# A change to a kernel

A Trainium2 kernel in raw Bass. Each change is traced through the code before it is run; then its result is given, and at the end why.

## The inputs

From the reference program:

~~~python
kernel_name = 'mk_sandwich_d1_jaxref_r8_60c4e7'
~~~

The reference program's inputs, by name, type and shape:

~~~text
L0_attn_x: float32 [2, 1024, 128]
L0_attn_Wq: float32 [128, 1024]
L0_attn_Wk: float32 [128, 1024]
L0_attn_Wv: float32 [128, 1024]
L0_attn_Wo: float32 [1024, 128]
L0_attn_bo: float32 [128]
L0_attn_rel_pos_bias: float32 [16, 128]
L0_ffn_Wfc_s: float32 [128, 512]
L0_ffn_bfc_s: float32 [512]
L0_ffn_Wproj_s: float32 [512, 128]
L0_ffn_bproj_s: float32 [128]
L0_ffn_Wr: float32 [128, 8]
L0_ffn_Wfc: float32 [8, 128, 512]
L0_ffn_bfc: float32 [8, 512]
L0_ffn_Wproj: float32 [8, 512, 128]
L0_ffn_bproj: float32 [8, 128]
~~~

## The kernel

This version passes the check below. Parts that the changes do not touch are left out, as marked.

~~~python
from contextlib import ExitStack
import concourse.bass as bass
from concourse import mybir
def transformer_block(
    nc: bass.Bass,
    x: bass.AP,
    Wq: bass.AP,
    Wk: bass.AP,
    Wv: bass.AP,
    Wo: bass.AP,
    bo: bass.AP,
    rel_pos_bias: bass.AP,
    Wfc_s: bass.AP,
    bfc_s: bass.AP,
    Wproj_s: bass.AP,
    bproj_s: bass.AP,
    Wr: bass.AP,
    Wfc: bass.AP,
    bfc: bass.AP,
    Wproj: bass.AP,
    bproj: bass.AP,
    out: bass.AP,
):
    f32 = mybir.dt.float32
    f32r = mybir.dt.float32r
    ALU = mybir.AluOpType
    ACT = mybir.ActivationFunctionType
    AX = mybir.AxisListType.X
    P = 128
    B, T, D = x.shape
    H, R = rel_pos_bias.shape
    HD = Wq.shape[1]
    DH = HD // H
    NB = B * T // P
    QB = T // P
    S = B * QB
    CH = 4
    W = CH * P
    NC = QB // CH
    E = Wr.shape[1]
    NE = E + 1
    HID = Wfc_s.shape[1]
    HB = HID // P
    NCH = NB // CH
    EPS = 1e-5
    MASKED = 1e30
    SCALE = -1.0 / DH
    assert (P, D, R, DH, B, NC) == (128, 128, 128, 64, 2, 2)
    LAG = 3
    GROUPS = [1 if i < CH else 2 for i in range(QB)]
    G_UNIT = sum(GROUPS)
    G_HEAD = B * G_UNIT
    def group_of(s, g):
        return (s // QB) * G_UNIT + sum(GROUPS[: s % QB]) + g
    PV_SLOT = {}
    WO_SLOT = {}
    for _b in range(B):
        PV_SLOT[QB * _b + QB] = (_b, 0, 0, CH)
        WO_SLOT[QB * _b + QB + 1] = (_b, 0)
        PV_SLOT[QB * _b + QB + 3] = (_b, 1, 0, 3)
        PV_SLOT[QB * _b + QB + 4] = (_b, 1, 3, QB)
        WO_SLOT[QB * _b + QB + 6] = (_b, 1)
    QK_SLOT = {2: (0, 1, 0), 5: (0, 1, 1), QB + 2: (1, 0, 0), QB + 5: (1, 0, 1)}
    TAIL = max(WO_SLOT) + 1
    SHARED_ORDER = sorted([*QK_SLOT, *[s % S for s in WO_SLOT]])
    N_SHARED = len(SHARED_ORDER)
    def shared_index(h, s, last):
        k = SHARED_ORDER.index(s)
        if isinstance(h, int) and h == 0:
            return NC + k - sum(t - S < s for t in WO_SLOT if t >= S)
        skipped = sum(t < s for t in QK_SLOT if t >= QB) if last else 0
        return h * N_SHARED + k - skipped
    N_TURN = H * 2 * P // W
    v_dram = nc.dram_tensor("v_scratch", (B * T, HD), f32, kind="Internal").ap()
    bias_dram = nc.dram_tensor("bias_scratch", (H, 3 * P), f32, kind="Internal").ap()
    ctx = ExitStack()
    with ctx:
        def sb(name, shape, dt=f32):
            return ctx.enter_context(nc.sbuf_tensor(name, shape, dt))
        def pb(name, shape):
            return ctx.enter_context(nc.psum_tensor(name, shape, f32))
        def sem(name):
            return ctx.enter_context(nc.semaphore(name))
        x_sb = sb("x_sb", [P, NB, D])
        normed = sb("normed", [P, NB, D])
        acc = sb("acc", [P, NB, D])
        nT_hi = sb("nT_hi", [P, B * T], f32r)
        nT_lo = sb("nT_lo", [P, B * T], f32r)
        wqk = sb("wqk", [P, H, 2 * DH])
# ... lines 90 to 92 left out
        wo = sb("wo", [P, H, D])
# ... lines 94 to 96 left out
        bias_all = sb("bias_all", [P, H, 2 * P])
        bias_b = [sb(f"bias_{b}", [P, 2 * P]) for b in range(B)]
        q_hl = [sb(f"q_hl{b}", [P, T], f32r) for b in range(B)]
        k_hl = [sb(f"k_hl{b}", [P, 2, T], f32r) for b in range(B)]
        v_raw = [sb(f"v_raw{b}", [P, QB, DH]) for b in range(B)]
        v_hl = [sb(f"v_hl{b}", [P, QB, 2 * DH], f32r) for b in range(B)]
        probs = [sb(f"probs{r}", [P, T]) for r in range(4)]
        pT_hi = [sb(f"pT_hi{c}", [P, CH * (c + 1), W], f32r) for c in range(NC)]
        pT_lo = [sb(f"pT_lo{c}", [P, CH * (c + 1), W], f32r) for c in range(NC)]
        oT = [sb(f"oT{c}", [P, W]) for c in range(NC)]
        far_min = sb("far_min", [P, S])
        row_min = sb("row_min", [P, S])
        row_sum = sb("row_sum", [P, S])
        row_inv = sb("row_inv", [P, S])
        ident = sb("ident", [P, P])
# ... lines 112 to 135 left out
        top = [sb(f"top{i}", [P, NB]) for i in range(2)]
        first = sb("first", [P, NB])
        gate = sb("gate", [P, NB, NE])
        gate_T = sb("gate_T", [NE, B * T])
        score_ps = [pb(f"score_ps{r}", [P, T]) for r in range(2)]
        trans_ps = [pb(f"trans_ps{r}", [P, W]) for r in range(2)]
        out_ps = pb("out_ps", [P, W])
        shared_ps = pb("shared_ps", [P, W])
# ... lines 144 to 152 left out
        bias_turn_psum = sem("bias_turn_psum")
        bias_turned = sem("bias_turned")
# ... lines 155 to 157 left out
        wqk_scaled = sem("wqk_scaled")
# ... lines 159 to 172 left out
        bias_ready = sem("bias_ready")
        v_loaded = [sem(f"v_loaded{b}") for b in range(B)]
        v_hi_done = sem("v_hi_done")
        v_ready = sem("v_ready")
        qk_psum = sem("qk_psum")
        qk_hi = sem("qk_hi")
        k_lo = sem("k_lo")
        k_copied = [sem(f"k_copied{b}") for b in range(B)]
        scores_ready = sem("scores_ready")
        far_ready = sem("far_ready")
        min_ready = sem("min_ready")
        probs_ready = sem("probs_ready")
        pT_psum = sem("pT_psum")
        pT_hi_ready = sem("pT_hi_ready")
        pT_ready = sem("pT_ready")
        inv_ready = sem("inv_ready")
        oT_psum = sem("oT_psum")
        oT_ready = sem("oT_ready")
        wo_psum = sem("wo_psum")
        shared_free = sem("shared_free")
        moe_w_loaded = [sem(f"moe_w_loaded{i}") for i in range(2)]
        wfc_hi_done = sem("wfc_hi_done")
        wfc_ready = sem("wfc_ready")
# ... lines 196 to 215 left out
        def _(sp):
# ... lines 217 to 230 left out
            for t in range(NB):
                sp.wait_ge(v_evac_act, t + 1)
                sp.wait_ge(v_evac_dve, t + 1)
                sp.dma_start(v_dram[t * P:(t + 1) * P, :], probs[t % 4][:]).then_inc(v_stored[t % 4], 16)
            def load_v(h, b):
                src = bass.AP(v_dram.tensor, h * DH + b * T * HD, [[HD, P], [P * HD, QB], [1, DH]])
                sp.dma_start(v_raw[b][:], src).then_inc(v_loaded[b], 16)
            def copy_k(h, b):
                sp.wait_ge(k_lo, h * 2 * B + 2 * b + 2)
                sp.dma_start(k_hl[b][0:DH, :, :].bitcast(f32), k_hl[b][DH:P, :, :].bitcast(f32))\
                  .then_inc(k_copied[b], 16)
            def head(h, last=False):
                if not (isinstance(h, int) and h == 0):
                    sp.wait_ge(v_ready, h * B)
                load_v(h, 1)
                copy_k(h, 1)
                if not last:
                    sp.wait_ge(v_ready, h * B + 1)
                    load_v(h + 1, 0)
                    copy_k(h + 1, 0)
            copy_k(0, 0)
            for r in range(4):
                sp.wait_ge(v_stored[r], 16 * (NB // 4))
            load_v(0, 0)
            head(0)
# ... lines 256 to 258 left out
            def load_expert(i, wf, wp):
                sp.dma_start(wfc_raw[i][:], wf).then_inc(moe_w_loaded[i], 16)
                sp.dma_start(wproj[i][:], wp).then_inc(moe_w_loaded[i], 16)
            load_expert(0, Wfc_s, Wproj_s.rearrange("(k p) n -> p k n", p=P))
            load_expert(1, Wfc[0, :, :], Wproj[0, :, :].rearrange("(k p) n -> p k n", p=P))
            def expert_src(e):
                return (bass.AP(Wfc.tensor, (e - 1) * (D * HID), [[HID, P], [1, HID]]),
                        bass.AP(Wproj.tensor, (e - 1) * (D * HID), [[D, P], [P * D, HB], [1, D]]))
            def reload(e, i):
                sp.wait_ge(moe_psum, (e - 1) * NCH)
                load_expert(i, *expert_src(e))
# ... lines 270 to 279 left out
        def _(pool):
            own = [0]
            def then_wait(ins):
                own[0] += 1
                ins.then_inc(pool_done, 1)
                pool.wait_ge(pool_done, own[0])
# ... lines 286 to 301 left out
            def split_wqk(h):
                pool.sem_inc(pool_passed, 1)
                pool.tensor_copy(wqk_hi[:], wqk[:, h, :]).then_inc(wqk_hi_done, 1)
                pool.wait_ge(wqk_hi_done, h + 1)
                pool.sem_inc(pool_passed, 1)
                pool.tensor_tensor(wqk_lo[:], wqk[:, h, :], wqk_hi[:], ALU.subtract).then_inc(wqk_ready, 1)
            def take_bias(h, b):
                pool.sem_inc(pool_passed, 1)
                pool.tensor_copy(bias_b[b][:], bias_all[:, h, :]).then_inc(bias_ready, 1)
            for c in range(NC):
                for part in (pT_hi, pT_lo):
                    zero = part[c][:, CH * c + CH - 1, (CH - 2) * P:(CH - 1) * P]
                    pool.tensor_scalar(zero, ident[:], 0.0, None, ALU.mult).then_inc(zeros_ready, 1)
            def split_v(h, b):
                n = h * B + b
                pool.wait_ge(v_loaded[b], h * 16 + 16)
                pool.sem_inc(pool_passed, 1)
                pool.tensor_copy(v_hl[b][:, :, 0:DH], v_raw[b][:]).then_inc(v_hi_done, 1)
                pool.wait_ge(v_hi_done, n + 1)
                pool.tensor_tensor(v_hl[b][:, :, DH:2 * DH], v_raw[b][:], v_hl[b][:, :, 0:DH],
                                   ALU.subtract).then_inc(v_ready, 1)
            def head(h, last=False):
                zero = isinstance(h, int) and h == 0
                if not zero:
                    pool.wait_ge(min_ready, h * S)
                take_bias(h, 1)
                if not zero:
                    pool.wait_ge(oT_psum, h * (B * NC))
                split_v(h, 1)
                if last:
                    return
                pool.wait_ge(qk_psum, h * (2 * B) + 2 * B)
                split_wqk(h + 1)
                pool.wait_ge(min_ready, h * S + QB)
                take_bias(h + 1, 0)
                pool.wait_ge(oT_psum, h * (B * NC) + NC)
                split_v(h + 1, 0)
            pool.wait_ge(wqk_scaled, 1)
            pool.wait_ge(bias_turned, N_TURN)
            split_wqk(0)
            take_bias(0, 0)
            split_v(0, 0)
            head(0)
            with pool.Fori(1, H - 1) as h:
                head(h)
            head(H - 1, last=True)
            pool.wait_ge(small_loaded, 16 * 7)
            then_wait(pool.tensor_copy(wr_hi[:], wr[:]))
            pool.tensor_tensor(wr_lo[:], wr[:], wr_hi[:], ALU.subtract).then_inc(wr_ready, 1)
            def split_wfc(e, i):
                pool.wait_ge(moe_w_loaded[i], (e - i) * 16 + 32)
                pool.sem_inc(pool_passed, 1)
                pool.tensor_copy(wfc_hi[i], wfc_raw[i][:]).then_inc(wfc_hi_done, 1)
                pool.wait_ge(wfc_hi_done, e + 1)
                pool.tensor_tensor(wfc_lo[i], wfc_raw[i][:], wfc_hi[i], ALU.subtract).then_inc(wfc_ready, 1)
            pool.wait_ge(oT_psum, H * B * NC)
            split_wfc(0, 0)
            split_wfc(1, 1)
            def resplit(e, i):
                pool.wait_ge(fc_psum, (e - 1) * (NCH * HB))
                split_wfc(e, i)
# ... lines 363 to 367 left out
        def _(act):
            act.wait_ge(var_ready, 1)
            act.activation(std[:], var_eps[:], ACT.Sqrt).then_inc(std_ready, 1)
            def nT_evac(n):
                for c in range(NCH):
                    act.wait_ge(nT_psum, n * NCH + c + 1)
                    act.activation(nT_hi[:, c * W:(c + 1) * W], trans_ps[c % 2][:], ACT.Copy)\
                       .then_inc(nT_hi_ready, 1)
# ... lines 376 to 386 left out
            def exp(h, s):
                n = P * (s % QB + 1)
                act.wait_ge(min_ready, h * S + s + 1)
                act.activation(probs[s % 4][:, 0:n], score_ps[s % 2][:, 0:n], ACT.Exp,
                               bias=row_min[:, s:s + 1], scale=-1.0,
                               accum_out=row_sum[:, s:s + 1]).then_inc(probs_ready, 1)
            def split_hi(h, s):
                b, i = divmod(s, QB)
                c, q = divmod(i, CH)
                u = h * (B * NC) + b * NC + c
                if q == 0 and not (isinstance(u, int) and u < NC):
                    act.wait_ge(oT_psum, u - (NC - 1))
                for g in range(GROUPS[i]):
                    k = group_of(s, g)
                    m = min(CH, i + 1 - CH * g)
                    act.wait_ge(pT_psum, h * G_HEAD + k + 1)
                    act.activation(pT_hi[c][:, CH * g:CH * g + m, q * P:(q + 1) * P],
                                   trans_ps[k % 2][:, 0:m * P].rearrange("p (m q) -> p m q", q=P),
                                   ACT.Copy).then_inc(pT_hi_ready, 1)
            def copy_oT(h, b, c, j0, j1):
                if j1 < CH * (c + 1):
                    return
                act.wait_ge(oT_psum, h * (B * NC) + b * NC + c + 1)
                act.activation(oT[c][:], out_ps[:], ACT.Copy).then_inc(oT_ready, 1)
            def split_qk_hi(h, b, half):
                act.wait_ge(qk_psum, h * (2 * B) + 2 * b + half + 1)
                if not (isinstance(h, int) and h == 0):
                    act.wait_ge(scores_ready, h * S + QB * b + QB - S)
                cols = slice(half * W, (half + 1) * W)
                act.activation(q_hl[b][0:DH, cols], shared_ps[0:DH, :], ACT.Copy)
                act.activation(k_hl[b][DH:P, 0, cols], shared_ps[DH:P, :], ACT.Copy).then_inc(qk_hi, 1)
            def slot(h, s, carried, last):
                if s >= LAG:
                    split_hi(h, s - LAG)
                elif carried:
                    split_hi(h - 1, s - LAG + S)
                if s < S:
                    exp(h, s)
                if s in PV_SLOT:
                    copy_oT(h, *PV_SLOT[s])
                if carried and s + S in PV_SLOT:
                    copy_oT(h - 1, *PV_SLOT[s + S])
                if s in QK_SLOT:
                    nxt, b, half = QK_SLOT[s]
                    if not (nxt and last):
                        split_qk_hi(h + nxt, b, half)
# ... lines 433 to 455 left out
            def gelu(e, c, i):
                for k in range(HB):
                    act.wait_ge(fc_psum, e * (NCH * HB) + c * HB + k + 1)
                    if k == 0 and not (isinstance(e, int) and e == 0 and c < 2):
                        act.wait_ge(moe_psum, e * NCH + c - 1)
                    act.sem_inc(act_passed, 1)
                    act.activation(hidden[c % 2][k // 2][:, (k % 2) * W:(k % 2 + 1) * W], banks[k],
                                   ACT.Gelu_apprx_tanh, bias=bfc_cols[:, bass.ds(e * HB + k, 1)]).then_inc(hidden_ready, 1)
# ... lines 464 to 475 left out
        def _(dve):
            own = [0]
            def then_wait(ins):
                own[0] += 1
                ins.then_inc(dve_done, 1)
                dve.wait_ge(dve_done, own[0])
# ... lines 482 to 486 left out
            def moments(src, lo, hi):
                for t in range(lo, hi):
                    last = dve.bn_stats(stats[:, t, :], src[:, t, :])
                then_wait(last)
                for t in range(lo, hi):
                    last = dve.bn_aggr(mv[:, t, :], stats[:, t, :])
                then_wait(last)
                dve.tensor_scalar(var_eps[:, lo:hi], mv[:, lo:hi, 1], EPS, None, ALU.add).then_inc(var_ready, 1)
            def inverse_std(n, lo, hi):
                r, v, t = rstd[:, lo:hi], var_eps[:, lo:hi], newton[:, lo:hi]
                dve.wait_ge(std_ready, n)
                then_wait(dve.reciprocal(r, std[:, lo:hi]))
                then_wait(dve.tensor_tensor(t, r, r, ALU.mult))
                then_wait(dve.tensor_tensor(t, t, v, ALU.mult))
                then_wait(dve.tensor_scalar(t, t, -0.5, 1.5, ALU.mult, ALU.add))
                then_wait(dve.tensor_tensor(r, r, t, ALU.mult))
            def normalise(dst, src, lo, hi, each=None):
                for t in range(lo, hi):
                    last = dve.tensor_scalar(dst[:, t, :], src[:, t, :], mv[:, t, 0:1], rstd[:, t:t + 1],
                                             ALU.subtract, ALU.mult)
                    if each is not None:
                        last.then_inc(each, 1)
                return last
            def nT_evac(n):
                for c in range(NCH):
                    dve.wait_ge(nT_hi_ready, n * NCH + c + 1)
                    dve.tensor_tensor(nT_lo[:, c * W:(c + 1) * W], trans_ps[c % 2][:],
                                      nT_hi[:, c * W:(c + 1) * W], ALU.subtract).then_inc(nT_ready, 1)
# ... lines 515 to 518 left out
            dve.wait_ge(attn_w_loaded, 16 * 5)
            dve.tensor_scalar(wqk[:, :, 0:DH], wqk[:, :, 0:DH], SCALE, None, ALU.mult).then_inc(wqk_scaled, 1)
            nT_evac(0)
            for t in range(NB):
                dve.wait_ge(v_psum, 2 * t + 2)
                if t >= 4:
                    dve.wait_ge(v_stored[t % 4], 16 * (t // 4))
                dve.tensor_copy(probs[t % 4][:, W:2 * W], banks[(2 * t + 1) % 4]).then_inc(v_evac_dve, 1)
            for t in range(NB):
                last = dve.tensor_copy(acc[:, t, :], bo_rows[:])
            then_wait(last)
            def row_minimum(h, s):
                b, i = divmod(s, QB)
                ps = score_ps[s % 2]
                n, near = P * (i + 1), min(2 * P, P * (i + 1))
                dve.wait_ge(scores_ready, h * S + s + 1)
                if i == 0:
                    dve.wait_ge(bias_ready, h * B + b + 1)
                start = 3e38
                if i >= 2:
                    dve.tensor_reduce(far_min[:, s:s + 1], ps[:, 0:n - near], AX, ALU.min)\
                       .then_inc(far_ready, 1)
                    dve.wait_ge(far_ready, h * (B * (QB - 2)) + b * (QB - 2) + i - 1)
                    start = far_min[:, s:s + 1]
                dve.sem_inc(dve_passed, 1)
                dve.tensor_tensor_reduce(out=ps[:, n - near:n], in0=ps[:, n - near:n],
                                         in1=bias_b[b][:, 2 * P - near:2 * P], scale=1.0, scalar=start,
                                         op0=ALU.add, op1=ALU.min,
                                         accum_out=row_min[:, s:s + 1]).then_inc(min_ready, 1)
            def split_lo(h, s):
                b, i = divmod(s, QB)
                c, q = divmod(i, CH)
                for g in range(GROUPS[i]):
                    k = group_of(s, g)
                    m = min(CH, i + 1 - CH * g)
                    dst = (slice(None), slice(CH * g, CH * g + m), slice(q * P, (q + 1) * P))
                    dve.wait_ge(pT_hi_ready, h * G_HEAD + k + 1)
                    dve.tensor_tensor(pT_lo[c][dst], trans_ps[k % 2][:, 0:m * P].rearrange("p (m q) -> p m q", q=P),
                                      pT_hi[c][dst], ALU.subtract).then_inc(pT_ready, 1)
            def invert_sums(h, b, c, j0, j1):
                if j0 > 0:
                    return
                s = QB * b + CH * c
                dve.wait_ge(probs_ready, h * S + s + CH)
                dve.reciprocal(row_inv[:, s:s + CH], row_sum[:, s:s + CH]).then_inc(inv_ready, 1)
            def add_head(h, b, c):
                n = h * (B * NC) + b * NC + c + 1
                dve.wait_ge(wo_psum, n)
                dve.wait_ge(inv_ready, n)
                for j in range(CH):
                    t = QB * b + CH * c + j
                    last = dve.scalar_tensor_tensor(out=acc[:, t, :], in0=shared_ps[:, j * P:(j + 1) * P],
                                                    scalar=row_inv[:, t:t + 1], in1=acc[:, t, :],
                                                    op0=ALU.mult, op1=ALU.add)
                last.then_inc(shared_free, 1)
            def split_qk_lo(h, b, half):
                cols = slice(half * W, (half + 1) * W)
                dve.wait_ge(qk_hi, h * (2 * B) + 2 * b + half + 1)
                dve.tensor_tensor(k_hl[b][DH:P, 1, cols], shared_ps[DH:P, :], k_hl[b][DH:P, 0, cols],
                                  ALU.subtract).then_inc(k_lo, 1)
                dve.tensor_tensor(q_hl[b][DH:P, cols], shared_ps[0:DH, :], q_hl[b][0:DH, cols],
                                  ALU.subtract).then_inc(shared_free, 1)
            def slot(h, s, carried, last):
                if s < S:
                    row_minimum(h, s)
                if s >= LAG:
                    split_lo(h, s - LAG)
                elif carried:
                    split_lo(h - 1, s - LAG + S)
                for slots, do in ((PV_SLOT, invert_sums), (WO_SLOT, add_head)):
                    if s in slots:
                        do(h, *slots[s])
                    if carried and s + S in slots:
                        do(h - 1, *slots[s + S])
                if s in QK_SLOT:
                    nxt, b, half = QK_SLOT[s]
                    if not (nxt and last):
                        split_qk_lo(h + nxt, b, half)
# ... lines 597 to 605 left out
            for s in range(S, TAIL):
                if s - LAG < S:
                    split_lo(H - 1, s - LAG)
                if s in PV_SLOT:
                    invert_sums(H - 1, *PV_SLOT[s])
                if s in WO_SLOT:
                    add_head(H - 1, *WO_SLOT[s])
            dve.wait_ge(shared_free, H * N_SHARED)
            moments(acc, 0, NB)
            inverse_std(2, 0, NB)
            then_wait(normalise(normed, acc, 0, NB))
            then_wait(dve.tensor_tensor(x_sb[:], x_sb[:], normed[:], ALU.add))
            moments(x_sb, 0, NB)
            inverse_std(3, 0, NB)
# ... lines 620 to 655 left out
            def add_expert(e, c):
                dve.wait_ge(moe_psum, e * NCH + c + 1)
                if not (isinstance(e, int) and e == 0):
                    dve.wait_ge(moe_added, e * NCH + c - NCH + 1)
                for j in range(CH):
                    t = CH * c + j
                    last = dve.scalar_tensor_tensor(out=acc[:, t, :], in0=trans_ps[c % 2][:, j * P:(j + 1) * P],
                                                    scalar=gate[:, t, bass.ds(e, 1)], in1=acc[:, t, :],
                                                    op0=ALU.mult, op1=ALU.add)
                last.then_inc(moe_added, 1)
# ... lines 666 to 683 left out
        def _(pe):
            def three(dst, w_hi, w_lo, m_hi, m_lo, start=True, stop=True):
                pe.matmul(dst, w_hi, m_hi, start=start, stop=False)
                pe.matmul(dst, w_hi, m_lo, start=False, stop=False)
                return pe.matmul(dst, w_lo, m_hi, start=False, stop=stop)
            def transposes(n):
                for c in range(NCH):
                    pe.wait_ge(normed_ready, n * NB + CH * (c + 1))
                    if c >= 2:
                        pe.wait_ge(nT_ready, n * NCH + c - 1)
                    for j in range(CH):
                        last = pe.transpose(trans_ps[c % 2][:, j * P:(j + 1) * P], normed[:, CH * c + j, :], ident[:])
                    last.then_inc(nT_psum, 1)
# ... lines 697 to 711 left out
            for n in range(N_TURN):
                if n >= 2:
                    pe.wait_ge(bias_turned, n - 1)
                pe.matmul(trans_ps[n % 2][:], exchange[:], bias_flat[:, n * W:(n + 1) * W],
                          start=True, stop=True).then_inc(bias_turn_psum, 1)
            def project_qk(h, b, half, before):
                pe.wait_ge(wqk_ready, h + 1)
                if not (isinstance(before, int) and before == 0):
                    pe.wait_ge(shared_free, before)
                cols = slice(b * T + half * W, b * T + (half + 1) * W)
                three(shared_ps[:], wqk_hi[:], wqk_lo[:], nT_hi[:, cols], nT_lo[:, cols]).then_inc(qk_psum, 1)
            def scores(h, s):
                b, i = divmod(s, QB)
                if i == 0:
                    pe.wait_ge(k_copied[b], h * 16 + 16)
                if not (isinstance(h, int) and h == 0 and s < 2):
                    pe.wait_ge(probs_ready, h * S + s - 1)
                q = q_hl[b][:, i * P:(i + 1) * P]
                n = P * (i + 1 + (i % CH == 0))
                at = 0
                for end in [n] if n <= W else [W, n]:
                    for part in range(2):
                        last = pe.matmul(score_ps[s % 2][:, at:end], q, k_hl[b][:, part, at:end],
                                         start=part == 0, stop=part == 1)
                    at = end
                last.then_inc(scores_ready, 1)
            def transpose_probs(h, s):
                i = s % QB
                pe.wait_ge(probs_ready, h * S + s + 1)
                for g in range(GROUPS[i]):
                    k = group_of(s, g)
                    if not (isinstance(h, int) and h == 0 and k < 2):
                        pe.wait_ge(pT_ready, h * G_HEAD + k - 1)
                    for j in range(CH * g, min(CH * (g + 1), i + 1)):
                        o = (j - CH * g) * P
                        last = pe.transpose(trans_ps[k % 2][:, o:o + P], probs[s % 4][:, j * P:(j + 1) * P], ident[:])
                    last.then_inc(pT_psum, 1)
            def values(h, b, c, j0, j1):
                u = h * (B * NC) + b * NC + c
                nk = CH * (c + 1)
                if j0 == 0:
                    pe.wait_ge(pT_ready, h * G_HEAD + group_of(QB * b + CH * c + CH - 1, c) + 1)
                    if c == 0:
                        pe.wait_ge(v_ready, h * B + b + 1)
                    if isinstance(u, int) and u == 0:
                        pe.wait_ge(zeros_ready, 2 * NC)
                    else:
                        pe.wait_ge(oT_ready, u)
                for j in range(j0, j1):
                    q0 = min(max(0, j - CH * c), CH - 2) * P
                    for part in (pT_hi, pT_lo):
                        last = pe.matmul(out_ps[:, q0:W], v_hl[b][:, j, :], part[c][:, j, q0:W],
                                         start=j == 0 and part is pT_hi, stop=j == nk - 1 and part is pT_lo)
                if j1 == nk:
                    last.then_inc(oT_psum, 1)
            def project_out(h, b, c, before):
                pe.wait_ge(oT_ready, h * (B * NC) + b * NC + c + 1)
                pe.wait_ge(shared_free, before)
                for j in range(CH):
                    last = pe.matmul(shared_ps[:, j * P:(j + 1) * P], oT[c][:, j * P:(j + 1) * P],
                                     wo[:, h, :], start=True, stop=True)
                last.then_inc(wo_psum, 1)
            def slot(h, s, carried, last):
                scores(h, s)
                if s >= LAG:
                    transpose_probs(h, s - LAG)
                elif carried:
                    transpose_probs(h - 1, s - LAG + S)
                if carried and s + S in PV_SLOT:
                    values(h - 1, *PV_SLOT[s + S])
                if s in PV_SLOT:
                    values(h, *PV_SLOT[s])
                if carried and s + S in WO_SLOT:
                    project_out(h - 1, *WO_SLOT[s + S], shared_index(h, s, last))
                if s in WO_SLOT:
                    project_out(h, *WO_SLOT[s], shared_index(h, s, last))
                if s in QK_SLOT:
                    nxt, b, half = QK_SLOT[s]
                    if not (nxt and last):
                        project_qk(h + nxt, b, half, shared_index(h, s, last))
            pe.wait_ge(attn_w_loaded, 16 * 5)
            for half in range(2):
                project_qk(0, 0, half, half)
            pe.wait_ge(shared_free, NC)
            for s in range(S):
                slot(0, s, False, False)
            with pe.Fori(1, H - 1) as h:
                for s in range(S):
                    slot(h, s, True, False)
            for s in range(S):
                slot(H - 1, s, True, True)
            due = sorted(t for t in WO_SLOT if t >= S)
            for s in range(S, TAIL):
                if s - LAG < S:
                    transpose_probs(H - 1, s - LAG)
                if s in PV_SLOT:
                    values(H - 1, *PV_SLOT[s])
                if s in WO_SLOT:
                    project_out(H - 1, *WO_SLOT[s], H * N_SHARED - len(due) + due.index(s))
            pe.wait_ge(shared_free, H * N_SHARED)
            transposes(1)
            pe.transpose(shared_ps[:, 0:NE * HB], bfc_rows[:], ident[0:NE * HB, 0:NE * HB]).then_inc(bfc_T_psum, 1)
            pe.wait_ge(wr_ready, 1)
            for t in range(NB):
# ... lines 816 to 820 left out
            def hidden_units(e, c, i):
                for k in range(HB):
                    if not (isinstance(e, int) and e == 0 and c == 0):
                        pe.wait_ge(hidden_ready, e * (NCH * HB) + (c - 1) * HB + k + 1)
                    ws, ts = slice(k * P, (k + 1) * P), slice(c * W, (c + 1) * W)
                    three(banks[k], wfc_hi[i][:, ws], wfc_lo[i][:, ws], nT_hi[:, ts], nT_lo[:, ts])\
                        .then_inc(fc_psum, 1)
            def second_layer(e, c, i):
                pe.wait_ge(hidden_ready, e * (NCH * HB) + c * HB + HB)
                if not (isinstance(e, int) and e == 0 and c < 2):
                    pe.wait_ge(moe_added, e * NCH + c - 1)
                for j in range(CH):
                    for k in range(HB):
                        o = (k % 2) * W + j * P
                        last = pe.matmul(trans_ps[c % 2][:, j * P:(j + 1) * P], hidden[c % 2][k // 2][:, o:o + P],
                                         wproj[i][:, k, :], start=k == 0, stop=k == HB - 1)
                last.then_inc(moe_psum, 1)
            def expert(e, i, before):
                pe.wait_ge(wfc_ready, e + 1)
                for c in range(NCH):
                    hidden_units(e, c, i)
                    if c:
                        second_layer(e, c - 1, i)
                    else:
                        second_layer(before, NCH - 1, 1 - i)
# ... lines 846 to 873 left out
_INS = ["L0_attn_x", "L0_attn_Wq", "L0_attn_Wk", "L0_attn_Wv", "L0_attn_Wo", "L0_attn_bo",
        "L0_attn_rel_pos_bias", "L0_ffn_Wfc_s", "L0_ffn_bfc_s", "L0_ffn_Wproj_s", "L0_ffn_bproj_s",
        "L0_ffn_Wr", "L0_ffn_Wfc", "L0_ffn_bfc", "L0_ffn_Wproj", "L0_ffn_bproj"]
def kernel(**inputs):
# ... lines 878 to 883 left out
    for name in _INS:
        a = _np.ascontiguousarray(inputs[name])
        arrays[f"in_{name}"] = a
        args.append(nc.dram_tensor(f"in_{name}", a.shape, _mybir.dt.from_np(a.dtype), kind="ExternalInput").ap())
    shape = inputs["L0_attn_x"].shape
    args.append(nc.dram_tensor("out_0", shape, _mybir.dt.float32, kind="ExternalOutput").ap())
# ... lines 890 to 893 left out
~~~

## The check

Each version is built for the chip and then run in the instruction-level simulator with its race detector on. The run must end, and the outputs must be finite and agree with the reference within bounds. A version can fail by a data race, a semaphore race, a deadlock, NaN or inf, wrong values, a read of memory that it has not written, or a refusal by the build. The simulator fills memory that was never written with NaN and refuses most reads of bytes that still belong to an earlier tile.

## Change 1, to the kernel above

~~~diff
--- before.py
+++ after.py
@@ -46,7 +46,7 @@
     MASKED = 1e30
     SCALE = -1.0 / DH
     assert (P, D, R, DH, B, NC) == (128, 128, 128, 64, 2, 2)
-    LAG = 3
+    LAG = 2
     GROUPS = [1 if i < CH else 2 for i in range(QB)]
     G_UNIT = sum(GROUPS)
     G_HEAD = B * G_UNIT
@@ -55,21 +55,17 @@
     PV_SLOT = {}
     WO_SLOT = {}
     for _b in range(B):
-        PV_SLOT[QB * _b + QB] = (_b, 0, 0, CH)
-        WO_SLOT[QB * _b + QB + 1] = (_b, 0)
-        PV_SLOT[QB * _b + QB + 3] = (_b, 1, 0, 3)
-        PV_SLOT[QB * _b + QB + 4] = (_b, 1, 3, QB)
-        WO_SLOT[QB * _b + QB + 6] = (_b, 1)
-    QK_SLOT = {2: (0, 1, 0), 5: (0, 1, 1), QB + 2: (1, 0, 0), QB + 5: (1, 0, 1)}
+        PV_SLOT[QB * _b + 6] = (_b, 0, 0, 2)
+        PV_SLOT[QB * _b + 7] = (_b, 0, 2, CH)
+        WO_SLOT[QB * _b + 8] = (_b, 0)
+        PV_SLOT[QB * _b + 10] = (_b, 1, 0, 3)
+        PV_SLOT[QB * _b + 11] = (_b, 1, 3, 6)
+        PV_SLOT[QB * _b + 12] = (_b, 1, 6, QB)
+        WO_SLOT[QB * _b + 13] = (_b, 1)
+    QK_SLOT = {1: (0, 1, 0), 4: (0, 1, 1), QB + 1: (1, 0, 0), QB + 4: (1, 0, 1)}
     TAIL = max(WO_SLOT) + 1
-    SHARED_ORDER = sorted([*QK_SLOT, *[s % S for s in WO_SLOT]])
-    N_SHARED = len(SHARED_ORDER)
-    def shared_index(h, s, last):
-        k = SHARED_ORDER.index(s)
-        if isinstance(h, int) and h == 0:
-            return NC + k - sum(t - S < s for t in WO_SLOT if t >= S)
-        skipped = sum(t < s for t in QK_SLOT if t >= QB) if last else 0
-        return h * N_SHARED + k - skipped
+    SHARED_USE = sorted([(s, "qk", n, b, half) for s, (n, b, half) in QK_SLOT.items()]
+                        + [(s % S, "wo", -(s // S), b, c) for s, (b, c) in WO_SLOT.items()])
     N_TURN = H * 2 * P // W
     v_dram = nc.dram_tensor("v_scratch", (B * T, HD), f32, kind="Internal").ap()
     bias_dram = nc.dram_tensor("bias_scratch", (H, 3 * P), f32, kind="Internal").ap()
@@ -104,6 +100,7 @@
         pT_hi = [sb(f"pT_hi{c}", [P, CH * (c + 1), W], f32r) for c in range(NC)]
         pT_lo = [sb(f"pT_lo{c}", [P, CH * (c + 1), W], f32r) for c in range(NC)]
         oT = [sb(f"oT{c}", [P, W]) for c in range(NC)]
+        head_out = [sb(f"head_out{c}", [P, W]) for c in range(NC)]
         far_min = sb("far_min", [P, S])
         row_min = sb("row_min", [P, S])
         row_sum = sb("row_sum", [P, S])
@@ -136,7 +133,7 @@
         top = [sb(f"top{i}", [P, NB]) for i in range(2)]
         first = sb("first", [P, NB])
         gate = sb("gate", [P, NB, NE])
-        gate_T = sb("gate_T", [NE, B * T])
+        gate_T = wqk[0:NE, :, :].rearrange("p h c -> p (h c)")
         score_ps = [pb(f"score_ps{r}", [P, T]) for r in range(2)]
         trans_ps = [pb(f"trans_ps{r}", [P, W]) for r in range(2)]
         out_ps = pb("out_ps", [P, W])
@@ -176,7 +173,10 @@
         v_ready = sem("v_ready")
         qk_psum = sem("qk_psum")
         qk_hi = sem("qk_hi")
-        k_lo = sem("k_lo")
+        qk_lo = sem("qk_lo")
+        q_copied = [sem(f"q_copied{b}") for b in range(B)]
+        acc_started = sem("acc_started")
+        acc_added = sem("acc_added")
         k_copied = [sem(f"k_copied{b}") for b in range(B)]
         scores_ready = sem("scores_ready")
         far_ready = sem("far_ready")
@@ -189,7 +189,7 @@
         oT_psum = sem("oT_psum")
         oT_ready = sem("oT_ready")
         wo_psum = sem("wo_psum")
-        shared_free = sem("shared_free")
+        wo_scaled = sem("wo_scaled")
         moe_w_loaded = [sem(f"moe_w_loaded{i}") for i in range(2)]
         wfc_hi_done = sem("wfc_hi_done")
         wfc_ready = sem("wfc_ready")
@@ -235,20 +235,24 @@
             def load_v(h, b):
                 src = bass.AP(v_dram.tensor, h * DH + b * T * HD, [[HD, P], [P * HD, QB], [1, DH]])
                 sp.dma_start(v_raw[b][:], src).then_inc(v_loaded[b], 16)
-            def copy_k(h, b):
-                sp.wait_ge(k_lo, h * 2 * B + 2 * b + 2)
+            def place_qk(h, b):
+                sp.wait_ge(qk_lo, h * (2 * B) + 2 * b + 2)
+                for part in range(2):
+                    sp.dma_start(q_hl[b][part * DH:(part + 1) * DH, :].bitcast(f32),
+                                 k_hl[b][0:DH, part, :].bitcast(f32)).then_inc(q_copied[b], 16)
+                sp.wait_ge(q_copied[b], h * 32 + 32)
                 sp.dma_start(k_hl[b][0:DH, :, :].bitcast(f32), k_hl[b][DH:P, :, :].bitcast(f32))\
                   .then_inc(k_copied[b], 16)
             def head(h, last=False):
                 if not (isinstance(h, int) and h == 0):
                     sp.wait_ge(v_ready, h * B)
                 load_v(h, 1)
-                copy_k(h, 1)
+                place_qk(h, 1)
                 if not last:
                     sp.wait_ge(v_ready, h * B + 1)
                     load_v(h + 1, 0)
-                    copy_k(h + 1, 0)
-            copy_k(0, 0)
+                    place_qk(h + 1, 0)
+            place_qk(0, 0)
             for r in range(4):
                 sp.wait_ge(v_stored[r], 16 * (NB // 4))
             load_v(0, 0)
@@ -320,31 +324,51 @@
                 pool.wait_ge(v_hi_done, n + 1)
                 pool.tensor_tensor(v_hl[b][:, :, DH:2 * DH], v_raw[b][:], v_hl[b][:, :, 0:DH],
                                    ALU.subtract).then_inc(v_ready, 1)
-            def head(h, last=False):
-                zero = isinstance(h, int) and h == 0
-                if not zero:
-                    pool.wait_ge(min_ready, h * S)
-                take_bias(h, 1)
-                if not zero:
-                    pool.wait_ge(oT_psum, h * (B * NC))
-                split_v(h, 1)
-                if last:
-                    return
-                pool.wait_ge(qk_psum, h * (2 * B) + 2 * B)
-                split_wqk(h + 1)
-                pool.wait_ge(min_ready, h * S + QB)
-                take_bias(h + 1, 0)
-                pool.wait_ge(oT_psum, h * (B * NC) + NC)
-                split_v(h + 1, 0)
-            pool.wait_ge(wqk_scaled, 1)
-            pool.wait_ge(bias_turned, N_TURN)
+            pool.wait_ge(acc_started, 1)
+            def add_head(h, b, c):
+                n = h * (B * NC) + b * NC + c
+                pool.wait_ge(wo_scaled, n + 1)
+                if not (isinstance(n, int) and n == 0):
+                    pool.wait_ge(acc_added, n)
+                blocks = slice(QB * b + CH * c, QB * b + CH * (c + 1))
+                pool.tensor_tensor(acc[:, blocks, :], acc[:, blocks, :],
+                                   head_out[c][:].rearrange("p (t d) -> p t d", d=D), ALU.add)\
+                    .then_inc(acc_added, 1)
+            def slot(h, s, carried, last):
+                if carried and s + S in WO_SLOT:
+                    add_head(h - 1, *WO_SLOT[s + S])
+                if s in WO_SLOT:
+                    add_head(h, *WO_SLOT[s])
+                if s == 1:
+                    if carried:
+                        pool.wait_ge(min_ready, h * S)
+                    take_bias(h, 1)
+                if s == 5:
+                    pool.wait_ge(qk_psum, h * (2 * B) + 2 * B)
+                    if not last:
+                        split_wqk(h + 1)
+                    if carried:
+                        pool.wait_ge(oT_psum, h * (B * NC))
+                    split_v(h, 1)
+                if s == QB and not last:
+                    pool.wait_ge(min_ready, h * S + QB)
+                    take_bias(h + 1, 0)
+                if s == QB + 5 and not last:
+                    pool.wait_ge(oT_psum, h * (B * NC) + NC)
+                    split_v(h + 1, 0)
             split_wqk(0)
             take_bias(0, 0)
             split_v(0, 0)
-            head(0)
+            for s in range(S):
+                slot(0, s, False, False)
             with pool.Fori(1, H - 1) as h:
-                head(h)
-            head(H - 1, last=True)
+                for s in range(S):
+                    slot(h, s, True, False)
+            for s in range(S):
+                slot(H - 1, s, True, True)
+            for s in range(S, TAIL):
+                if s in WO_SLOT:
+                    add_head(H - 1, *WO_SLOT[s])
             pool.wait_ge(small_loaded, 16 * 7)
             then_wait(pool.tensor_copy(wr_hi[:], wr[:]))
             pool.tensor_tensor(wr_lo[:], wr[:], wr_hi[:], ALU.subtract).then_inc(wr_ready, 1)
@@ -412,16 +436,13 @@
                 act.wait_ge(qk_psum, h * (2 * B) + 2 * b + half + 1)
                 if not (isinstance(h, int) and h == 0):
                     act.wait_ge(scores_ready, h * S + QB * b + QB - S)
-                cols = slice(half * W, (half + 1) * W)
-                act.activation(q_hl[b][0:DH, cols], shared_ps[0:DH, :], ACT.Copy)
-                act.activation(k_hl[b][DH:P, 0, cols], shared_ps[DH:P, :], ACT.Copy).then_inc(qk_hi, 1)
+                act.activation(k_hl[b][:, 0, half * W:(half + 1) * W], shared_ps[:], ACT.Copy).then_inc(qk_hi, 1)
             def slot(h, s, carried, last):
                 if s >= LAG:
                     split_hi(h, s - LAG)
                 elif carried:
                     split_hi(h - 1, s - LAG + S)
-                if s < S:
-                    exp(h, s)
+                exp(h, s)
                 if s in PV_SLOT:
                     copy_oT(h, *PV_SLOT[s])
                 if carried and s + S in PV_SLOT:
@@ -526,7 +547,7 @@
                 dve.tensor_copy(probs[t % 4][:, W:2 * W], banks[(2 * t + 1) % 4]).then_inc(v_evac_dve, 1)
             for t in range(NB):
                 last = dve.tensor_copy(acc[:, t, :], bo_rows[:])
-            then_wait(last)
+            last.then_inc(acc_started, 1)
             def row_minimum(h, s):
                 b, i = divmod(s, QB)
                 ps = score_ps[s % 2]
@@ -561,31 +582,29 @@
                 s = QB * b + CH * c
                 dve.wait_ge(probs_ready, h * S + s + CH)
                 dve.reciprocal(row_inv[:, s:s + CH], row_sum[:, s:s + CH]).then_inc(inv_ready, 1)
-            def add_head(h, b, c):
-                n = h * (B * NC) + b * NC + c + 1
-                dve.wait_ge(wo_psum, n)
-                dve.wait_ge(inv_ready, n)
-                for j in range(CH):
-                    t = QB * b + CH * c + j
-                    last = dve.scalar_tensor_tensor(out=acc[:, t, :], in0=shared_ps[:, j * P:(j + 1) * P],
-                                                    scalar=row_inv[:, t:t + 1], in1=acc[:, t, :],
-                                                    op0=ALU.mult, op1=ALU.add)
-                last.then_inc(shared_free, 1)
+            def scale_head(h, b, c):
+                n = h * (B * NC) + b * NC + c
+                dve.wait_ge(wo_psum, n + 1)
+                dve.wait_ge(inv_ready, n + 1)
+                if not (isinstance(n, int) and n < NC):
+                    dve.wait_ge(acc_added, n - (NC - 1))
+                blocks = slice(QB * b + CH * c, QB * b + CH * (c + 1))
+                dve.tensor_tensor(head_out[c][:].rearrange("p (t d) -> p t d", d=D),
+                                  shared_ps[:].rearrange("p (t d) -> p t d", d=D),
+                                  row_inv[:, blocks].unsqueeze(2).broadcast_to([P, CH, D]),
+                                  ALU.mult).then_inc(wo_scaled, 1)
             def split_qk_lo(h, b, half):
                 cols = slice(half * W, (half + 1) * W)
                 dve.wait_ge(qk_hi, h * (2 * B) + 2 * b + half + 1)
-                dve.tensor_tensor(k_hl[b][DH:P, 1, cols], shared_ps[DH:P, :], k_hl[b][DH:P, 0, cols],
-                                  ALU.subtract).then_inc(k_lo, 1)
-                dve.tensor_tensor(q_hl[b][DH:P, cols], shared_ps[0:DH, :], q_hl[b][0:DH, cols],
-                                  ALU.subtract).then_inc(shared_free, 1)
+                dve.tensor_tensor(k_hl[b][:, 1, cols], shared_ps[:], k_hl[b][:, 0, cols],
+                                  ALU.subtract).then_inc(qk_lo, 1)
             def slot(h, s, carried, last):
-                if s < S:
-                    row_minimum(h, s)
+                row_minimum(h, s)
                 if s >= LAG:
                     split_lo(h, s - LAG)
                 elif carried:
                     split_lo(h - 1, s - LAG + S)
-                for slots, do in ((PV_SLOT, invert_sums), (WO_SLOT, add_head)):
+                for slots, do in ((PV_SLOT, invert_sums), (WO_SLOT, scale_head)):
                     if s in slots:
                         do(h, *slots[s])
                     if carried and s + S in slots:
@@ -609,8 +628,8 @@
                 if s in PV_SLOT:
                     invert_sums(H - 1, *PV_SLOT[s])
                 if s in WO_SLOT:
-                    add_head(H - 1, *WO_SLOT[s])
-            dve.wait_ge(shared_free, H * N_SHARED)
+                    scale_head(H - 1, *WO_SLOT[s])
+            dve.wait_ge(acc_added, H * B * NC)
             moments(acc, 0, NB)
             inverse_std(2, 0, NB)
             then_wait(normalise(normed, acc, 0, NB))
@@ -714,10 +733,20 @@
                     pe.wait_ge(bias_turned, n - 1)
                 pe.matmul(trans_ps[n % 2][:], exchange[:], bias_flat[:, n * W:(n + 1) * W],
                           start=True, stop=True).then_inc(bias_turn_psum, 1)
-            def project_qk(h, b, half, before):
+            def wait_shared(h, s, last):
+                uses = [u for u in SHARED_USE if u[0] < s and not (isinstance(h, int) and h == 0 and u[2] < 0)
+                        and not (last and u[2] > 0)]
+                if isinstance(h, int) and h == 0 and not uses:
+                    pe.wait_ge(qk_lo, NC)
+                    return
+                _, kind, n, b, part = uses[-1] if uses else SHARED_USE[-1]
+                n = h + n if uses else h - 1
+                if kind == "qk":
+                    pe.wait_ge(qk_lo, n * (2 * B) + 2 * b + part + 1)
+                else:
+                    pe.wait_ge(wo_scaled, n * (B * NC) + b * NC + part + 1)
+            def project_qk(h, b, half):
                 pe.wait_ge(wqk_ready, h + 1)
-                if not (isinstance(before, int) and before == 0):
-                    pe.wait_ge(shared_free, before)
                 cols = slice(b * T + half * W, b * T + (half + 1) * W)
                 three(shared_ps[:], wqk_hi[:], wqk_lo[:], nT_hi[:, cols], nT_lo[:, cols]).then_inc(qk_psum, 1)
             def scores(h, s):
@@ -735,17 +764,17 @@
                                          start=part == 0, stop=part == 1)
                     at = end
                 last.then_inc(scores_ready, 1)
-            def transpose_probs(h, s):
+            def transpose_probs(h, s, g):
                 i = s % QB
-                pe.wait_ge(probs_ready, h * S + s + 1)
-                for g in range(GROUPS[i]):
-                    k = group_of(s, g)
-                    if not (isinstance(h, int) and h == 0 and k < 2):
-                        pe.wait_ge(pT_ready, h * G_HEAD + k - 1)
-                    for j in range(CH * g, min(CH * (g + 1), i + 1)):
-                        o = (j - CH * g) * P
-                        last = pe.transpose(trans_ps[k % 2][:, o:o + P], probs[s % 4][:, j * P:(j + 1) * P], ident[:])
-                    last.then_inc(pT_psum, 1)
+                k = group_of(s, g)
+                if g == 0:
+                    pe.wait_ge(probs_ready, h * S + s + 1)
+                if not (isinstance(h, int) and h == 0 and k < 2):
+                    pe.wait_ge(pT_ready, h * G_HEAD + k - 1)
+                for j in range(CH * g, min(CH * (g + 1), i + 1)):
+                    o = (j - CH * g) * P
+                    last = pe.transpose(trans_ps[k % 2][:, o:o + P], probs[s % 4][:, j * P:(j + 1) * P], ident[:])
+                last.then_inc(pT_psum, 1)
             def values(h, b, c, j0, j1):
                 u = h * (B * NC) + b * NC + c
                 nk = CH * (c + 1)
@@ -764,35 +793,48 @@
                                          start=j == 0 and part is pT_hi, stop=j == nk - 1 and part is pT_lo)
                 if j1 == nk:
                     last.then_inc(oT_psum, 1)
-            def project_out(h, b, c, before):
-                pe.wait_ge(oT_ready, h * (B * NC) + b * NC + c + 1)
-                pe.wait_ge(shared_free, before)
-                for j in range(CH):
+            def project_out(h, b, c, j0, j1):
+                if j0 == 0:
+                    pe.wait_ge(oT_ready, h * (B * NC) + b * NC + c + 1)
+                for j in range(j0, j1):
                     last = pe.matmul(shared_ps[:, j * P:(j + 1) * P], oT[c][:, j * P:(j + 1) * P],
                                      wo[:, h, :], start=True, stop=True)
-                last.then_inc(wo_psum, 1)
-            def slot(h, s, carried, last):
-                scores(h, s)
-                if s >= LAG:
-                    transpose_probs(h, s - LAG)
-                elif carried:
-                    transpose_probs(h - 1, s - LAG + S)
-                if carried and s + S in PV_SLOT:
-                    values(h - 1, *PV_SLOT[s + S])
-                if s in PV_SLOT:
-                    values(h, *PV_SLOT[s])
-                if carried and s + S in WO_SLOT:
-                    project_out(h - 1, *WO_SLOT[s + S], shared_index(h, s, last))
-                if s in WO_SLOT:
-                    project_out(h, *WO_SLOT[s], shared_index(h, s, last))
+                if j1 == CH:
+                    last.then_inc(wo_psum, 1)
+            def fillers(h, s, last):
+                first = isinstance(h, int) and h == 0
+                pieces = []
+                for n, at in ((h - 1, s + S), (h, s)):
+                    if at >= S and first:
+                        continue
+                    if at in PV_SLOT:
+                        b, c, j0, j1 = PV_SLOT[at]
+                        pieces += [lambda n=n, b=b, c=c, j=j: values(n, b, c, j, j + 1) for j in range(j0, j1)]
+                    if at in WO_SLOT:
+                        b, c = WO_SLOT[at]
+                        pieces.append(lambda n=n, b=b, c=c: (wait_shared(h, s, last), project_out(n, b, c, 0, 2)))
+                        pieces.append(lambda n=n, b=b, c=c: project_out(n, b, c, 2, CH))
                 if s in QK_SLOT:
                     nxt, b, half = QK_SLOT[s]
                     if not (nxt and last):
-                        project_qk(h + nxt, b, half, shared_index(h, s, last))
+                        pieces.append(lambda: (wait_shared(h, s, last), project_qk(h + nxt, b, half)))
+                return pieces
+            def slot(h, s, carried, last):
+                scores(h, s)
+                pieces = fillers(h, s, last)
+                n, t = (h, s - LAG) if s >= LAG else (h - 1, s - LAG + S)
+                if s >= LAG or carried:
+                    for g in range(GROUPS[t % QB]):
+                        transpose_probs(n, t, g)
+                        if pieces:
+                            pieces.pop(0)()
+                for piece in pieces:
+                    piece()
             pe.wait_ge(attn_w_loaded, 16 * 5)
             for half in range(2):
-                project_qk(0, 0, half, half)
-            pe.wait_ge(shared_free, NC)
+                if half:
+                    pe.wait_ge(qk_lo, 1)
+                project_qk(0, 0, half)
             for s in range(S):
                 slot(0, s, False, False)
             with pe.Fori(1, H - 1) as h:
@@ -800,15 +842,16 @@
                     slot(h, s, True, False)
             for s in range(S):
                 slot(H - 1, s, True, True)
-            due = sorted(t for t in WO_SLOT if t >= S)
+            carried_uses = sorted(t for t in WO_SLOT if t >= S)
             for s in range(S, TAIL):
                 if s - LAG < S:
-                    transpose_probs(H - 1, s - LAG)
+                    for g in range(GROUPS[(s - LAG) % QB]):
+                        transpose_probs(H - 1, s - LAG, g)
                 if s in PV_SLOT:
                     values(H - 1, *PV_SLOT[s])
                 if s in WO_SLOT:
-                    project_out(H - 1, *WO_SLOT[s], H * N_SHARED - len(due) + due.index(s))
-            pe.wait_ge(shared_free, H * N_SHARED)
+                    pe.wait_ge(wo_scaled, H * B * NC - len(carried_uses) + carried_uses.index(s))
+                    project_out(H - 1, *WO_SLOT[s], 0, CH)
             transposes(1)
             pe.transpose(shared_ps[:, 0:NE * HB], bfc_rows[:], ident[0:NE * HB, 0:NE * HB]).then_inc(bfc_T_psum, 1)
             pe.wait_ge(wr_ready, 1)
~~~

### Trace

1. Hunks in order.
- LAG goes 3 to 2; PV_SLOT, WO_SLOT and QK_SLOT are rescheduled; SHARED_USE replaces SHARED_ORDER.
- `head_out` is added (2 x 2 KiB per partition); `gate_T` becomes a view of `wqk`.
- Semaphores: `qk_lo`, `q_copied`, `acc_started`, `acc_added`, `wo_scaled` are added; `k_lo` and `shared_free` go.
- SP: `place_qk` moves q by DMA out of `k_hl[0:DH]`, then k into that half.
- Pool: `head` becomes slots with `add_head`; the waits on `wqk_scaled` and `bias_turned` go, and `acc_started` is waited on.
- ACT: one 128-partition copy into `k_hl[b][:, 0]`.
- DVE: `scale_head` writes `head_out`; `split_qk_lo` is one subtract.
- PE: `wait_shared`, per-group transposes, `fillers`.

2. Shared bank `shared_ps`. At the prologue, half 1 waits `qk_lo >= 1`. Slot 1 of head 0 finds no earlier use and waits `qk_lo >= NC = 2`. Slot 4 sees the use at slot 1, `(0,1,0)`: wait `qk_lo >= 3`. Slot 8 has WO `(0,0)`; the last use before it is slot 4: `qk_lo >= 4`. Slot 9 waits `wo_scaled >= 1`. For a middle head, slot 0 carries WO 16; no use is below 0, so SHARED_USE[-1] (slot 13, wo, b=0, c=1) gives `wo_scaled >= (h-1)*4+2`. In the last head, slots 9 and 12 are dropped, so slot 13 falls back to slot 8. Slot 16 in the tail waits `4H-2`, slot 21 `4H-1`. Every reuse waits on the DVE read that freed the bank, and ACT's read precedes that through `qk_hi`.

3. Does q staging overwrite data still needed? `split_qk_hi` waits `scores_ready, h * S + QB * b + QB - S`, the previous head's last score for that batch. The score itself waited `k_copied`, so the older DMAs are done. The two q DMAs share `q_copied[b]`, and SP waits `h * 32 + 32`, the full count of both, as the Trainium skill's DMA page requires. Only then does the k DMA overwrite `k_hl[0:DH]`. Its source rows `DH:P` were completed by `qk_lo`. That path closes.

4. LAG 2 and `probs[s % 4]`: exp(s) overwrites what row s-4 held. Row s-4 is transposed at PE slot s-2, ahead of scores(s), which exp needs through `min_ready`. TensorE matmuls complete in program order per the skill's tensor page, so this is ordered.

5. Values: slot 6 needs row 3, transposed in slot 5; slot 10 needs row 7, transposed in slot 9. Pieces are single j, and j = 0 still makes the waits. `oT_ready >= u` protects `out_ps`. `copy_oT` skips partial pieces and runs at 7, 12, 15 and 20. No cycle appears here.

6. Pool slots for a deadlock. Slot 5 waits `qk_psum >= 4h+4`, produced at PE slot 4, and `oT_psum >= 4h`, produced at PE slot 4 as carried slot 20. `add_head(h-1,1,1)` at slot 5 needs `wo_scaled` from DVE slot 5, behind row_minimum(5), whose bias was taken earlier. `split_wqk(h+1)` follows and PE needs it at slot 9. `split_v(h+1,0)` at slot 13 waits `oT_psum >= 4h+2`, produced at PE slot 12. DVE's `acc_added >= n - 1` for n >= 2 asks for the use two back of `head_out[c]`; it needs only Pool work of earlier slots. No circular wait.

7. `scale_head`: a PSUM operand, and a stride-0 SBUF operand `row_inv` starting at partition 0; only one tensor input is in PSUM, so it is legal. `head_out` is written by it before Pool reads it through `wo_scaled`. Pool touches only SBUF. `acc_added` chains successive adds, and DVE waits `H * B * NC` before `moments(acc, ...)`. `transposes(1)` waits `normed_ready`, hence after all of that.

8. Removed Pool waits. First `wqk_scaled`: `split_wqk(0)` reads `wqk[:, 0, :]`, scaled by DVE. `acc_started` is raised on a later DVE instruction, the last copy into `acc`; VectorE is strict FIFO, and the copies come after the waits on `v_psum`. Is the scaling covered? It sits far earlier on the same queue, ahead of many instructions, so `acc_started >= 1` covers it.

9. Next `bias_turned`: `take_bias(0, 0)` does `pool.tensor_copy(bias_b[b][:], bias_all[:, h, :])`. Who writes `bias_all`? PE forms the turned bias in `trans_ps` with `.then_inc(bias_turn_psum, 1)` and itself waits `bias_turned, n - 1` before reusing a bank, so `bias_turned` marks the evacuation out of PSUM. GpSimd cannot read PSUM, by the skill's PSUM page, so ACT or DVE evacuates; the exact lines are left out.

10. Could DVE's order cover it through `acc_started`? DVE's printed run is scaling, `nT_evac(0)`, the v copies, the `acc` copies: no evacuation of the bias lies between. Before the scaling, nine lines are hidden, but the turn reuses `trans_ps` behind the transposes that `nT_evac(0)` must drain, so an evacuation there is not plausible. That leaves ACT's unseen lines.

11. Is ACT's evacuation ordered before `acc_started` some other way? DVE waits on `v_psum` and `v_stored[t % 4]`. The latter reaches ACT only through `v_evac_act`, for v blocks up to NB - 5 = 11. The turn matmuls stand right before the q/k projection in PE's order, while DVE's v copies must finish before `split_qk_lo`; the v matmuls therefore precede the turn. Thus `acc_started` can rise while turns are in progress.

12. What else stands before the read on Pool? `split_wqk(0)` waits only `wqk_hi_done`, Pool's own. `sem_inc(pool_passed, 1)` is not a wait. `take_bias(0, 0)` follows directly. `take_bias(0, 1)` in slot 1 has no wait either, because `if carried` is false. Only at slot 5, with `qk_psum >= 4`, and slot 8, with `min_ready`, does Pool meet later producers: PE slot 1 waits `qk_lo >= 2`, hence `qk_hi`, hence ACT past its bias evacuations. So heads 1 and up are ordered, and both reads of head 0 are not. Formerly `pool.wait_ge(bias_turned, N_TURN)` closed them.

13. Remaining place: `gate_T` on `wqk`. The final `split_wqk(H - 1)` feeds `wqk_ready`, which all of the last head needs, so a gate write after the attention is behind it.

14. Weighing: the one open access is Pool's read of `bias_all` for head 0 against the PSUM evacuation that writes it. No semaphore orders them on the printed lines, so the race detector is expected to report it. The missing order holds on any timing and ranks first. The reservation is the unseen Pool lines, which might hold a wait. The forecast is a data race.

Verdict before the run: it fails with a data race (chance of passing: 12 in 100).

### Result

The version failed with a data race.

~~~text
RaceCondition: Single-core race (core 0)
READ(bias_all) without proper synchronization with prior op WRITE(bias_all) which is Activation instruction #22, but this READ is only synchronized with Activation instructions through #19.
Prior Instruction I-544 : ACT Activation wait:S[bias_turn_psum]>=1 out=[dt.float32@bias_all_set:[[4096, 128], [1, 512]]] in=[dt.float32@trans_ps0_set:[[512, 128], [1, 512]], 0, 1, 0] func=ActivationFunctionType.Copy  update:S[bias_turned]++1
Current Instruction I-273 :  PL TensorCopy out=[dt.float32@bias_0_set:[[256, 128], [1, 256]]] in=[dt.float32@bias_all_set:[[4096, 128], [1, 256]]]  update:S[bias_ready]++1
~~~

## Trying a fix

Step 12 names both exposed head 0 reads. The message confirms one: Pool I-273, `take_bias(0, 0)`, is ordered only through Activation #19, while Activation #22 (I-544) writes `bias_all` and raises `bias_turned`. Pool must again wait for all `N_TURN` evacuations; one wait before both reads supplies it.

~~~diff
--- before.py
+++ after.py
@@ -357,4 +357,5 @@
                     pool.wait_ge(oT_psum, h * (B * NC) + NC)
                     split_v(h + 1, 0)
+            pool.wait_ge(bias_turned, N_TURN)
             split_wqk(0)
             take_bias(0, 0)
~~~

The wait for `N_TURN` counts orders every write of `bias_all` before `take_bias(0, 0)` and `take_bias(0, 1)`. PE issues the turns before it needs `wqk_ready`, so no cycle is expected. `wqk_scaled` stays covered by `acc_started`, a later DVE instruction. The remaining risk is a second fault in the new q staging or shared-bank waits that the early stop hid; the recount of those counts found none. Chance of passing: 85 in 100.

The patched version passed the check.

The run confirms that the `bias_turned` wait removes the reported race; the patched version was not run on a chip. The patch cures the fault and keeps change 1. It also holds `split_wqk(0)`, which reads no bias, behind the turns; a wait directly before `take_bias(0, 0)` would spare that. "both exposed head 0 reads" is false: `take_bias(0, 1)` follows `split_v(0, 0)`, whose `v_loaded[0]` wait leads back to ACT.

## Why change 1 failed

The deciding rule is in the Trainium skill's big-picture page: engines run in parallel and only semaphores order them. Before the change `pool.wait_ge(bias_turned, N_TURN)` ordered Pool behind all the evacuations. The `wqk_scaled` wait is not needed: DVE issues the scaling earlier on the queue that raises `acc_started`. A chip could thus copy stale bias for head 0, batch 0; that was not run.

The trace in hindsight. The forecast was right, by the real cause: steps 9 to 11, and step 12 for `take_bias(0, 0)`, decided it with the deleted `bias_turned` wait.

Step 12 is false in "both reads of head 0 are not". Slot 1 of head 0 has no wait of its own before `take_bias(0, 1)`, but an earlier wait on Pool orders that read. `split_v(0, 0)` comes first and waits `v_loaded[0]` >= 16; SP issues that load after `place_qk(0, 0)`, which waits `qk_lo` >= 2, hence ACT's `qk_hi`. So one read is open, given that ACT evacuates the turns before `split_qk_hi`, which is likely but rests on left-out lines. "Only at slot 5" falls for the same reason.

Steps 9 to 11 guessed at left-out evacuation lines; I-544 confirms ACT for turn 0. The result also settles step 14's doubt about unseen Pool lines, and the patched version passed with the `bias_turned` wait alone.

To carry over. When a change replaces an engine's start-up waits with one new semaphore, follow the new semaphore back to every producer the deleted waits covered, and for each later read include waits inside intervening helpers.
